# Start-up of the conditioning path: the query embedding, its PSUM evacuation and the first-chunk work shared out among ScalarE, VectorE and GpSimd

A Trainium2 kernel in raw Bass, reviewed for correctness before it was run.

## The reference

~~~python
import numpy as np
import jax
import jax.numpy as jnp
def _softmax(x, axis=-1):
    return jax.nn.softmax(x, axis=axis)
def _gelu(x):
    return jax.nn.gelu(x, approximate=True)
def _silu(x):
    return jax.nn.silu(x)
def _sigmoid(x):
    return jax.nn.sigmoid(x)
def _layernorm(x, axis=-1, eps=1e-05):
    m = jnp.mean(x, axis=axis, keepdims=True)
    v = jnp.var(x, axis=axis, keepdims=True)
    return (x - m) / jnp.sqrt(v + eps)
def _scatter_add(tgt, idx, src, axis=0):
    return tgt.at[idx].add(src)
def _segment_sum(src, seg, n):
    return jax.ops.segment_sum(src, seg, n)
kernel_name = 'mk_adaln_ffn_d1_seqx_r8_f6dec9'
def setup_inputs(seed: int=0):
    np.random.seed(seed)
    _w = jnp.asarray
    def _rec_inputs():
        import jax
        import jax.numpy as jnp
        _rk = jax.random.key(seed)
        x = -8.015e-05 + 0.9999 * jax.random.normal(jax.random.fold_in(_rk, 1), (128, 32, 256), jnp.float32)
        _lenS = 32 - jax.random.randint(jax.random.fold_in(_rk, 7), (128,), 0, max(1, 32 // 4) + 1, jnp.int32)
        _lenS2 = 32 - jax.random.randint(jax.random.fold_in(_rk, 8), (128,), 0, max(1, 32 // 4) + 1, jnp.int32)
        cond_1024 = 0.00191187 + 0.999416 * jax.random.normal(jax.random.fold_in(_rk, 11), (128, 128), jnp.float32)
        return (x, cond_1024)
    x, cond_1024 = _rec_inputs()
    def _L0_cond_setup():
        import jax, jax.numpy as jnp
        import numpy as np
        B, N, V_DIM, Q_DIM = (32, 100, 256, 128)
        key = jax.random.key(seed)
        k1, k2, k3, k4 = jax.random.split(key, 4)
        v = jax.random.normal(k1, (B, N, V_DIM), dtype=jnp.float32)
        q = jax.random.normal(k2, (B, Q_DIM), dtype=jnp.float32)
        W3 = jax.random.normal(k3, (Q_DIM, V_DIM), dtype=jnp.float32) * (1.0 / np.sqrt(Q_DIM))
        b3 = jnp.zeros((V_DIM,), dtype=jnp.float32)
        W2 = jax.random.normal(k4, (V_DIM, V_DIM), dtype=jnp.float32) * (1.0 / np.sqrt(V_DIM))
        b2 = jnp.zeros((V_DIM,), dtype=jnp.float32)
        return {'v': v, 'q': q, 'W3': W3, 'b3': b3, 'W2': W2, 'b2': b2}
    _L0_cond_all = _L0_cond_setup()
    _L0_cond_in = {k: v for k, v in _L0_cond_all.items() if k in ('W3', 'b3', 'W2', 'b2')}
    del _L0_cond_all
    def _L0_ffn_setup():
        import jax, jax.numpy as jnp
        import numpy as np
        B, S, H, I, E, F, K, R, TOPK = (1, 128, 256, 176, 64, 8, 8, 8, 6)
        ISH = 2 * I
        def _fused_linear(x, W, qa, qb, scale, w):
            out = x @ W.T
            a = jnp.einsum('th,krh->tkr', x, qa)
            b = jnp.einsum('tkr,khr->tkh', a, qb)
            mix = jnp.einsum('tkh,tk->th', b, w)
            return out + scale[None, :] * mix
        def _moe_forward(hidden_states, gate_weight, inv_mapping, mask_up_W, gate_W, gate_qa, gate_qb, gate_scale, up_W, up_qa, up_qb, up_scale, down_W, down_qa, down_qb, down_scale, sh_gate_W, sh_up_W, sh_down_W):
            b, s, h = hidden_states.shape
            x = hidden_states.reshape(-1, h)
            T = x.shape[0]
            scores = jax.nn.softmax(x @ gate_weight.T, axis=-1)
            topk_w, topk_idx = jax.lax.top_k(scores, TOPK)
            w_dense = jnp.zeros((T, E), x.dtype).at[jnp.arange(T)[:, None], topk_idx].add(topk_w)
            flat = w_dense[:, inv_mapping]
            scalar = flat.sum(-1)
            soft = jax.nn.softmax(jnp.where(flat == 0, -1000000000.0, flat), axis=-1)
            def expert(muW, gW, gqa, gqb, gs, uW, uqa, uqb, us, dW, dqa, dqb, ds, w):
                xe = x + w @ muW.T
                gate = jax.nn.silu(_fused_linear(xe, gW, gqa, gqb, gs, w))
                up = _fused_linear(xe, uW, uqa, uqb, us, w)
                return _fused_linear(gate * up, dW, dqa, dqb, ds, w)
            outs = jax.vmap(expert, in_axes=(0,) * 13 + (1,))(mask_up_W, gate_W, gate_qa, gate_qb, gate_scale, up_W, up_qa, up_qb, up_scale, down_W, down_qa, down_qb, down_scale, soft)
            y = jnp.einsum('fth,tf->th', outs, scalar).reshape(b, s, h)
            sh = jax.nn.silu(hidden_states @ sh_gate_W.T) * (hidden_states @ sh_up_W.T) @ sh_down_W.T
            return y + sh
        key = jax.random.key(seed)
        ks = jax.random.split(key, 20)
        g = lambda k, shape, s=0.02: jax.random.normal(k, shape, jnp.float32) * s
        return {'hidden_states': jax.random.normal(ks[0], (B, S, H), jnp.float32), 'gate_weight': g(ks[1], (E, H)), 'inv_mapping': jnp.arange(E, dtype=jnp.int32).reshape(F, K), 'mask_up_W': g(ks[2], (F, H, K)), 'gate_W': g(ks[3], (F, I, H)), 'gate_qa': g(ks[4], (F, K, R, H)), 'gate_qb': g(ks[5], (F, K, I, R)), 'gate_scale': jnp.full((F, I), 0.1, jnp.float32), 'up_W': g(ks[6], (F, I, H)), 'up_qa': g(ks[7], (F, K, R, H)), 'up_qb': g(ks[8], (F, K, I, R)), 'up_scale': jnp.full((F, I), 0.1, jnp.float32), 'down_W': g(ks[9], (F, H, I)), 'down_qa': g(ks[10], (F, K, R, I)), 'down_qb': g(ks[11], (F, K, H, R)), 'down_scale': jnp.full((F, H), 0.1, jnp.float32), 'sh_gate_W': g(ks[12], (ISH, H)), 'sh_up_W': g(ks[13], (ISH, H)), 'sh_down_W': g(ks[14], (H, ISH))}
    _L0_ffn_all = _L0_ffn_setup()
    _L0_ffn_in = {k: v for k, v in _L0_ffn_all.items() if k in ('gate_weight', 'inv_mapping', 'mask_up_W', 'gate_W', 'gate_qa', 'gate_qb', 'gate_scale', 'up_W', 'up_qa', 'up_qb', 'up_scale', 'down_W', 'down_qa', 'down_qb', 'down_scale', 'sh_gate_W', 'sh_up_W', 'sh_down_W')}
    del _L0_ffn_all
    return {'x': x, 'cond_1024': cond_1024, 'L0_cond_W3': _L0_cond_in['W3'], 'L0_cond_b3': _L0_cond_in['b3'], 'L0_cond_W2': _L0_cond_in['W2'], 'L0_cond_b2': _L0_cond_in['b2'], 'L0_ffn_gate_weight': _L0_ffn_in['gate_weight'], 'L0_ffn_inv_mapping': _L0_ffn_in['inv_mapping'], 'L0_ffn_mask_up_W': _L0_ffn_in['mask_up_W'], 'L0_ffn_gate_W': _L0_ffn_in['gate_W'], 'L0_ffn_gate_qa': _L0_ffn_in['gate_qa'], 'L0_ffn_gate_qb': _L0_ffn_in['gate_qb'], 'L0_ffn_gate_scale': _L0_ffn_in['gate_scale'], 'L0_ffn_up_W': _L0_ffn_in['up_W'], 'L0_ffn_up_qa': _L0_ffn_in['up_qa'], 'L0_ffn_up_qb': _L0_ffn_in['up_qb'], 'L0_ffn_up_scale': _L0_ffn_in['up_scale'], 'L0_ffn_down_W': _L0_ffn_in['down_W'], 'L0_ffn_down_qa': _L0_ffn_in['down_qa'], 'L0_ffn_down_qb': _L0_ffn_in['down_qb'], 'L0_ffn_down_scale': _L0_ffn_in['down_scale'], 'L0_ffn_sh_gate_W': _L0_ffn_in['sh_gate_W'], 'L0_ffn_sh_up_W': _L0_ffn_in['sh_up_W'], 'L0_ffn_sh_down_W': _L0_ffn_in['sh_down_W']}
def reference(x, cond_1024, L0_cond_W3, L0_cond_b3, L0_cond_W2, L0_cond_b2, L0_ffn_gate_weight, L0_ffn_inv_mapping, L0_ffn_mask_up_W, L0_ffn_gate_W, L0_ffn_gate_qa, L0_ffn_gate_qb, L0_ffn_gate_scale, L0_ffn_up_W, L0_ffn_up_qa, L0_ffn_up_qb, L0_ffn_up_scale, L0_ffn_down_W, L0_ffn_down_qa, L0_ffn_down_qb, L0_ffn_down_scale, L0_ffn_sh_gate_W, L0_ffn_sh_up_W, L0_ffn_sh_down_W):
    import jax
    import jax.numpy as jnp
    def _L0_cond_ref(v, q, W3, b3, W2, b2):
        import jax, jax.numpy as jnp
        import numpy as np
        B, N, V_DIM, Q_DIM = (32, 100, 256, 128)
        q_emb = jax.nn.relu(q @ W3 + b3)
        n = v.shape[1]
        v_sum = jnp.sum(v, axis=1, keepdims=True)
        x = (n * v + v_sum) * q_emb[:, None, :]
        return jax.nn.relu(x @ W2 + b2)
    def _L0_ffn_ref(hidden_states, gate_weight, inv_mapping, mask_up_W, gate_W, gate_qa, gate_qb, gate_scale, up_W, up_qa, up_qb, up_scale, down_W, down_qa, down_qb, down_scale, sh_gate_W, sh_up_W, sh_down_W):
        import jax, jax.numpy as jnp
        import numpy as np
        B, S, H, I, E, F, K, R, TOPK = (1, 128, 256, 176, 64, 8, 8, 8, 6)
        ISH = 2 * I
        def _fused_linear(x, W, qa, qb, scale, w):
            out = x @ W.T
            a = jnp.einsum('th,krh->tkr', x, qa)
            b = jnp.einsum('tkr,khr->tkh', a, qb)
            mix = jnp.einsum('tkh,tk->th', b, w)
            return out + scale[None, :] * mix
        def _moe_forward(hidden_states, gate_weight, inv_mapping, mask_up_W, gate_W, gate_qa, gate_qb, gate_scale, up_W, up_qa, up_qb, up_scale, down_W, down_qa, down_qb, down_scale, sh_gate_W, sh_up_W, sh_down_W):
            b, s, h = hidden_states.shape
            x = hidden_states.reshape(-1, h)
            T = x.shape[0]
            scores = jax.nn.softmax(x @ gate_weight.T, axis=-1)
            topk_w, topk_idx = jax.lax.top_k(scores, TOPK)
            w_dense = jnp.zeros((T, E), x.dtype).at[jnp.arange(T)[:, None], topk_idx].add(topk_w)
            flat = w_dense[:, inv_mapping]
            scalar = flat.sum(-1)
            soft = jax.nn.softmax(jnp.where(flat == 0, -1000000000.0, flat), axis=-1)
            def expert(muW, gW, gqa, gqb, gs, uW, uqa, uqb, us, dW, dqa, dqb, ds, w):
                xe = x + w @ muW.T
                gate = jax.nn.silu(_fused_linear(xe, gW, gqa, gqb, gs, w))
                up = _fused_linear(xe, uW, uqa, uqb, us, w)
                return _fused_linear(gate * up, dW, dqa, dqb, ds, w)
            outs = jax.vmap(expert, in_axes=(0,) * 13 + (1,))(mask_up_W, gate_W, gate_qa, gate_qb, gate_scale, up_W, up_qa, up_qb, up_scale, down_W, down_qa, down_qb, down_scale, soft)
            y = jnp.einsum('fth,tf->th', outs, scalar).reshape(b, s, h)
            sh = jax.nn.silu(hidden_states @ sh_gate_W.T) * (hidden_states @ sh_up_W.T) @ sh_down_W.T
            return y + sh
        return _moe_forward(hidden_states, gate_weight, inv_mapping, mask_up_W, gate_W, gate_qa, gate_qb, gate_scale, up_W, up_qa, up_qb, up_scale, down_W, down_qa, down_qb, down_scale, sh_gate_W, sh_up_W, sh_down_W)
    x = x + _L0_ffn_ref(_L0_cond_ref(x, cond_1024, L0_cond_W3, L0_cond_b3, L0_cond_W2, L0_cond_b2), L0_ffn_gate_weight, L0_ffn_inv_mapping, L0_ffn_mask_up_W, L0_ffn_gate_W, L0_ffn_gate_qa, L0_ffn_gate_qb, L0_ffn_gate_scale, L0_ffn_up_W, L0_ffn_up_qa, L0_ffn_up_qb, L0_ffn_up_scale, L0_ffn_down_W, L0_ffn_down_qa, L0_ffn_down_qb, L0_ffn_down_scale, L0_ffn_sh_gate_W, L0_ffn_sh_up_W, L0_ffn_sh_down_W)
    return x
_drawn_inputs = setup_inputs
def setup_inputs(seed=0):
    import zlib
    import numpy as np
    out = dict(_drawn_inputs(seed))
    spreads = {'L0_cond_b3': (0.0, 0.1),
     'L0_cond_b2': (0.0, 0.8),
     'L0_ffn_gate_scale': (0.10000000149011612, 0.6),
     'L0_ffn_up_scale': (0.10000000149011612, 0.6),
     'L0_ffn_down_scale': (0.10000000149011612, 0.6)}
    factors = {'L0_ffn_mask_up_W': 64.0,
     'L0_ffn_gate_qa': 8.0,
     'L0_ffn_gate_qb': 8.0,
     'L0_ffn_up_qa': 8.0,
     'L0_ffn_up_qb': 8.0,
     'L0_ffn_down_qa': 8.0,
     'L0_ffn_down_qb': 8.0}
    for name, (base, spread) in spreads.items():
        noise = np.random.default_rng([zlib.crc32(name.encode()), seed]).standard_normal(out[name].shape)
        drawn = base * np.exp(spread * noise) if base else spread * noise
        out[name] = jnp.asarray(drawn.astype(out[name].dtype))
    for name, factor in factors.items():
        out[name] = (out[name] * factor).astype(out[name].dtype)
    return out
~~~

## The kernel before

This version passed the check below.

Parts that the change does not touch are left out, as marked.

~~~python
from contextlib import ExitStack, nullcontext
import concourse.bass as bass
from concourse import mybir
F32 = mybir.dt.float32
F32R = mybir.dt.float32r
I32 = mybir.dt.int32
ALU = mybir.AluOpType
ACT = mybir.ActivationFunctionType
AX = mybir.AxisListType.X
P = 128
BATCH, SEQ, H, COND = 128, 32, 256, 128
TOKENS = BATCH * SEQ
CH = 512
NCH = TOKENS // CH
CB = CH // SEQ
TT = CH // P
KH = H // P
E, F, K, R, TOPK = 64, 8, 8, 8, 6
KR = K * R
I = 176
TAIL = I - P
CW = KR + TAIL
ISH = 2 * I
SB = [(0, ISH - 2 * P), (ISH - 2 * P, P), (ISH - P, P)]
ROUTER = slice(P - E // 2, P)
assert SB[0][1] == ROUTER.start
XA, XGA, XC, XUB, XW = 0, P, 2 * P, 2 * P + CW, 3 * P + CW
QB = KH * XW
QGA, QGC, QUC, QUB = QB, QB + P, QB + P + CW, QB + P + 2 * CW
QW = 2 * P + 2 * CW
DN = QB + QW
SPLIT = DN + 2 * H
PIECES = NCH - 2
PW = -(-SPLIT // (2 * PIECES)) * 2
SPLITW = PW * PIECES
ADR = SPLITW
MU = ADR + 2 * KR
RAWW = MU + KH * P
SGW = 3 * 2 * P
BW2, BSG, BSD = 0, KH * H, KH * H + KH * SGW
BOOT = BSD + 3 * H
CONSTS = P + 3
NEG = -1.0e9
GONE = -3.0e38
ABSENT = 3.0e38
# ... lines 46 to 61 left out
def build(nc, xT, condT, W3, vecs, consts, inv, boot, raw_d, scale_d, outT):
    soft_d = nc.dram_tensor("soft_scratch", (NCH * (E + F), CH), F32, kind="Internal").ap()
    packed_d = nc.dram_tensor("packed_scratch", (NCH * 3 * E, CH), F32, kind="Internal").ap()
    with ExitStack() as ctx:
        def sb(name, cols, dt=F32):
            return ctx.enter_context(nc.sbuf_tensor(name, [P, cols], dt))
# ... lines 68 to 87 left out
        unused = sb("unused", KH)
        b3s, b2s = vec[:, 0:KH], vec[:, KH:2 * KH]
        tail2 = sb("tail_hi_lo", CH, F32R)
        RA = sb("arena_r", 16 * CH + 2 * SPLITW, F32R)
        FA = sb("arena_f", 13 * CH)
        used = 2 * KH * CH + CH + 5 * TT * E + TT * (E + F) + TT * E + 2 * CH + TT * 8 + 2 * TT + 2 * TT * F + KH * CB
        LEFT = 13 * CH - used - CH
        (W2s, SGs, SDs, xcs, hSs, sfs) = carve(
            RA, [2 * KH * H, 2 * KH * SGW, 2 * 3 * H, 2 * KH * CH, 3 * 2 * CH, 2 * CH])
        W2s = W2s.rearrange("p (s k m) -> p s k m", s=2, k=KH)
        SGs = SGs.rearrange("p (s k m) -> p s k m", s=2, k=KH)
        SDs = SDs.rearrange("p (s b m) -> p s b m", s=2, b=3)
# ... lines 100 to 107 left out
        lg, ex, rep, wsel, z, st, top = (v.rearrange("p (j e) -> p j e", j=TT)
                                         for v in (lg, ex, rep, wsel, z, st, top))
        W3s, cTs, invs = sS[:, 0:H], sS[:, H:H + BATCH], z[:, 0, :].bitcast(I32)
        invf, invn = ex[:, 0, :], ex[:, 1, :]
        SDraw = FA[:, used:used + 3 * H]
# ... lines 113 to 118 left out
        PS = ctx.enter_context(nc.psum_tensor("ps", [P, 8, CH], F32))
        pC, pA, pB, pG, pad, pa = (PS[:, n, :] for n in range(6))
        pY = PS[:, 6:8, :]
        APK = slice(P - 32, P - 32 + 3 * K)
        TAILS = slice(KR, CW)
        def sem(name):
            return ctx.enter_context(nc.semaphore(name))
        def sems(names):
            return [sem(n) for n in names.split()]
        def pairs(names):
            return [[sem(n + "_even"), sem(n + "_odd")] for n in names.split()]
        (q_in, consts_in, x_in, w2_in, sg_in, sd_in, raw_in, soft_out, y_out) = sems(
            "q_in consts_in x_in w2_in sg_in sd_in raw_in soft_out y_out")
        (inv_f, inv_n, inv_w, inv_c, onehot_ok, q_mm, q_ok, boot_hi, w2_lo, boot_lo, xc_hi0, h_hi0, hf0_ok) = sems(
            "inv_f inv_n inv_w inv_c onehot_ok q_mm q_ok boot_hi w2_lo boot_lo xc_hi0 h_hi0 hf0_ok")
        (vsum_ok, xsum_ok, xc0_ok, xc_ok, xc_hi, xc_lo, h_mm, hf_ok, h_hi, h_lo, rl_zero, rl_cp, tl_mm, lg_ok) = sems(
            "vsum_ok xsum_ok xc0_ok xc_ok xc_hi xc_lo h_mm hf_ok h_hi h_lo rl_zero rl_cp tl_mm lg_ok")
        (top_ok, absent_ok, rep_ok, dl_ok, ex_ok, sm_ok, rs_ok, wsel_ok, wn_ok, wT_mm, wT_cp, fl_mm) = sems(
            "top_ok absent_ok rep_ok dl_ok ex_ok sm_ok rs_ok wsel_ok wn_ok wT_mm wT_cp fl_mm")
# ... lines 138 to 163 left out
        def _(sp):
            sp.dma_start(y[:, :, 0:CH], xT[:, :, 0:CH]).then_inc(x_in, 16)
            sp.dma_start(W3s, W3).then_inc(q_in, 16)
            sp.dma_start(raw[:, BW2:BSG], boot[:, BW2:BSG]).then_inc(w2_in, 16)
            sp.dma_start(raw[:, BSG:BSD], boot[:, BSG:BSD]).then_inc(sg_in, 16)
            sp.dma_start(SDraw, boot[:, BSD:BOOT]).then_inc(sd_in, 16)
            with sp.Fori(1, NCH) as c:
# ... lines 171 to 175 left out
            def load_rest(e):
# ... lines 177 to 179 left out
                sp.dma_start(scb[:, :], bass.AP(row.tensor, row.offset, [[0, P], [1, QW + H]])).then_inc(raw_in, 16)
            sp.wait_ge(boot_hi, 3)
            sp.wait_ge(w2_lo, 1)
            sp.wait_ge(boot_lo, 2)
            load_split(0)
# ... lines 185 to 237 left out
                    continue
                with when(sp, t, (15, 16), more):
                    load_unit(nxt)
                if t == 2:
                    sp.wait_ge(soft_out, 64 * NCH)
                if t in (7, 15):
                    with sp.If(more):
                        next_split(cur.e + 2)
                if t in (8, 16):
                    with sp.If(more):
                        next_rest(cur.e + 1)
            with sp.Fori(0, NCH // 2) as c:
                for p in (0, 1):
                    sp.wait_ge(y_add[p], c + ((F - 1) * NCH // 2 + 1))
                    sp.dma_start(outT[:, :, bass.ds((c * 2 + p) * CH, CH)], y[:, :, bass.ds((c * 2 + p) * CH, CH)]
                                 ).then_inc(y_out, 16)
            sp.wait_ge(y_out, 16 * NCH)
        @block.tensor
        def _(pe):
            def product(out, parts, first=True, last=True):
                for n, (lhsT, rhs) in enumerate(parts):
                    mm = pe.matmul(out, lhsT, rhs, start=first and n == 0, stop=last and n == len(parts) - 1)
                return mm
            def three(w_hi, w_lo, v_hi, v_lo):
                return [(w_hi, v_hi), (w_lo, v_hi), (w_hi, v_lo)]
            pe.wait_ge(q_in, 16 * 3)
            for m in range(KH):
                mm = product(PS[:, 2, m * BATCH:(m + 1) * BATCH], [(W3s[:, m * P:(m + 1) * P], cTs)])
            mm.then_inc(q_mm, 1)
            def h_products(c):
                pe.wait_ge(xc_hi, c + 1)
                pe.wait_ge(xc_lo, c + 1)
                pe.wait_ge(hf_ok, c)
                for m in range(KH):
                    ms = slice(m * P, (m + 1) * P)
                    product(PS[:, m, :], [x for k in range(KH) for x in
                                               three(W2s[:, 0, k, ms], W2s[:, 1, k, ms], xcs[:, 0, k, :], xcs[:, 1, k, :])]).then_inc(h_mm, 1)
            def h_of(c):
                return [[hs[:, s, k, bass.ds(c * CH, CH)] for k in range(KH)] for s in (0, 1)]
            pe.wait_ge(boot_hi, 1)
            pe.wait_ge(w2_lo, 1)
            h_products(0)
            pe.wait_ge(consts_in, 16 * 2)
            pe.wait_ge(onehot_ok, 1)
            pe.wait_ge(boot_hi, 3)
            pe.wait_ge(boot_lo, 2)
            def shared_up(c, b):
                hh, hl = h_of(c)
                pe.wait_ge(s_mul, c * 3 + b)
                if b == 1:
                    pe.wait_ge(rl_cp, c + 1)
                for g in (0, 1):
                    ms = slice((2 * b + g) * P, (2 * b + g + 1) * P)
                    mm = product(PS[:, 4 + g, :], [x for k in range(KH) for x in
                                                     three(SGs[:, 0, k, ms], SGs[:, 1, k, ms], hh[k], hl[k])])
                mm.then_inc(sg_mm, 1)
            def shared_down(c, b):
                n = SB[b][1]
# ... lines 296 to 299 left out
                for m in range(KH):
                    ms = slice(m * P, (m + 1) * P)
                    mm = product(PS[:, 6 + m, :], three(SDs[0:n, 0, b, ms], SDs[0:n, 1, b, ms],
                                                        hSs[0:n, b, 0, :], hSs[0:n, b, 1, :]),
                                 first=b == 0, last=b == 2)
                mm.then_inc(sy_mm, 1)
            def gather(c):
                pe.wait_ge(wT_cp, c + 1)
                for j in range(TT // 2):
                    mm = product(PS[:, 3, (TT // 2 + j) * P:(TT // 2 + j + 1) * P],
                                 [(wTs[:, j * P:(j + 1) * P], onehot[:, :])])
                mm.then_inc(fl_mm, 1)
            def groups_to_rows(c):
                pe.wait_ge(soft_ok, c + 1)
                pe.wait_ge(tot_ok, c + 1)
                pe.wait_ge(sT_cp, c)
                for j in range(TT):
                    mm = pe.transpose(PS[0:E + F, 2, j * P:(j + 1) * P], st[:, j, :], eye)
                mm.then_inc(sT_mm, 1)
            def g_products(e, bank):
                pe.wait_ge(raw_in, e * 48 + 48)
                pe.wait_ge(a3_ok, e)
                pe.wait_ge(g3g_ok, e)
                pe.wait_ge(g3u_ok, e)
                product(bank[:, 0:XW], [(raw[:, MU + k * P:MU + (k + 1) * P], raw[:, k * XW:(k + 1) * XW])
                                        for k in range(KH)]).then_inc(g_mm, 1)
            def phase1(c, first, last):
# ... lines 327 to 335 left out
                for j in range(TT):
                    mm = pe.transpose(PS[:, 3, j * P:(j + 1) * P], RLs[:, j * P:(j + 1) * P], eye)
                mm.then_inc(tl_mm, 1)
                shared_up(c, 1)
                if last:
# ... lines 341 to 353 left out
                for j in range(TT // 2):
                    mm = pe.transpose(PS[:, 3, j * P:(j + 1) * P], wsel[:, 2 * j:2 * j + 2, :], eye)
                mm.then_inc(wT_mm, 1)
            chunks(pe, phase1)
            def w(n, s, at, width=P, rows=slice(0, P)):
# ... lines 359 to 363 left out
            def adapters_in(n, fresh):
# ... lines 365 to 368 left out
                pe.wait_ge(ap_ok[1 - n.p], n.last)
                product(pa, from_h(n, XA), last=False)
                pe.wait_ge(pka_in[n.p], n.same * 16 + 16)
                product(pa, [(A3[APK, n.w, :], Xg[n.p][APK, :])], first=False).then_inc(a_mm[n.p], 1)
            def down_adapter(n, fresh):
                if fresh:
# ... lines 375 to 380 left out
                pe.wait_ge(ad_sum[1 - n.p], n.last)
                product(pad, [(ADt[0:CW, n.w, 1, :], tail2[0:CW, :]),
                              (ADt[:, n.w, 0, :], Ahi[n.p]), (ADt[:, n.w, 0, :], Alo[n.p])]).then_inc(ad_mm[n.p], 1)
            def gate_up(n, fresh, starting=False):
# ... lines 385 to 388 left out
                pe.wait_ge(mulC[1 - n.p], n.last)
                product(pC[0:CW, :], from_h(n, XC, CW), last=False)
                pe.wait_ge(vg_hi[n.p], n.now)
                pe.wait_ge(vg_lo[n.p], n.now)
# ... lines 393 to 397 left out
                up = slice(KR, P)
                product(pC[0:CW, :], [
                    (w(n, 0, QGC, CW), Vg[n.p]), (w(n, 1, QGC, CW, packed), Xg[n.p][packed, :]),
                    (w(n, 0, QUC, CW), Vu[n.p]), (w(n, 1, QUC, CW, up), Xu[n.p][up, :])],
# ... lines 402 to 404 left out
                pe.wait_ge(silA[1 - n.p], n.last)
                product(pA, from_h(n, XGA) + [(w(n, 0, QGA), Vg[n.p]), (w(n, 1, QGA, P, packed), Xg[n.p][packed, :])]
                        ).then_inc(gA_mm[n.p], 1)
                if starting:
                    pe.wait_ge(sT_cp, NCH)
                pe.wait_ge(mulA[1 - n.p], n.last)
                product(pB, from_h(n, XUB) + [(w(n, 0, QUB), Vu[n.p]), (w(n, 1, QUB), Xu[n.p])]
                        ).then_inc(gB_mm[n.p], 1)
            def down(n):
                pe.wait_ge(y_add[1 - n.p], n.last)
                for m in range(KH):
                    dA = DN + m * P
                    product(pY[:, m, :], three(w(n, 0, dA), w(n, 1, dA), Ahi[n.p], Alo[n.p]), last=False)
                pe.wait_ge(hiC[n.p], n.now)
                pe.wait_ge(loC[n.p], n.now)
# ... lines 420 to 422 left out
                for m in range(KH):
                    dR = DN + H + m * P
                    mm = product(pY[:, m, :], three(w(n, 0, dR, P, r), w(n, 1, dR, P, r), Rhi[n.p][r, :], Rlo[n.p][r, :]),
                                 first=False)
                mm.then_inc(y_mm[n.p], 1)
            for prev, cur, nxt, (t, _j), more in steps(pe):
                if prev is None:
                    pe.wait_ge(s_mul, 3 * NCH)
                    adapters_in(cur, True)
                    gather(NCH - 1)
                    shared_down(NCH - 1, 2)
                    adapters_in(nxt, False)
                    gate_up(cur, True, starting=True)
                    pe.wait_ge(z_all, NCH)
                    pe.wait_ge(tot_ok, NCH)
                    g_products(1, pG)
                    continue
                with when(pe, t, (15, 16), more):
                    adapters_in(nxt, t in (7, 15))
                down_adapter(prev, t in (1, 9))
                with when(pe, t, (16,), more):
                    gate_up(cur, t in (8, 16))
                down(prev)
                if t in (8, 16):
                    with pe.If(more):
                        g_products(cur.e + 1, pG)
        @block.scalar
        def _(act):
            def copy(out, in_):
                return act.activation(out, in_, ACT.Copy)
            def load_silu():
                act.activation(unused[:, :], b2s, ACT.Silu)
            act.dma_start(cTs, condT).then_inc(q_in, 16)
            act.dma_start(vec[:, :], vecs).then_inc(q_in, 16)
            act.dma_start(cst[:, :], consts).then_inc(consts_in, 16)
            act.dma_start(invs, bass.AP(inv.tensor, 0, [[0, P], [1, E]])).then_inc(consts_in, 16)
            act.wait_ge(w2_in, 16)
            copy(W2s[:, 0].rearrange("p k m -> p (k m)"), raw[:, BW2:BSG]).then_inc(boot_hi, 1)
            def condition_high(c):
                act.wait_ge(xc0_ok, c + 1)
                act.wait_ge(xc_ok, c + 1)
                act.wait_ge(h_mm, c * KH)
                copy(xcs[:, 0], xc).then_inc(xc_hi, 1)
            def h_high(c):
                act.wait_ge(h_hi, c)
                act.wait_ge(h_lo, c)
                for m in range(KH):
                    act.wait_ge(h_mm, c * KH + m + 1)
                    last = act.activation(hf[:, m, :], PS[:, m, :], ACT.Relu, bias=b2s[:, m:m + 1])
                last.then_inc(hf_ok, 1)
                act.wait_ge(hf_ok, c + 1)
                copy(hs[:, 0, :, bass.ds(c * CH, CH)], hf).then_inc(h_hi, 1)
            act.wait_ge(xc0_ok, 1)
            copy(xcs[:, 0, 0], xc[:, 0]).then_inc(xc_hi0, 1)
            act.wait_ge(xc_ok, 1)
            copy(xcs[:, 0, 1], xc[:, 1]).then_inc(xc_hi, 1)
            act.wait_ge(sg_in, 16)
            copy(SGs[:, 0].rearrange("p k m -> p (k m)"), raw[:, BSG:BSD]).then_inc(boot_hi, 1)
            act.wait_ge(sd_in, 16)
            copy(SDs[:, 0].rearrange("p b m -> p (b m)"), SDraw).then_inc(boot_hi, 1)
            for m in range(KH):
                act.wait_ge(h_mm, m + 1)
                act.activation(hf[:, m, :], PS[:, m, :], ACT.Relu, bias=b2s[:, m:m + 1]
                               ).then_inc((hf0_ok, hf_ok)[m], 1)
                act.wait_ge((hf0_ok, hf_ok)[m], 1)
                copy(hs[:, 0, m, 0:CH], hf[:, m, :]).then_inc((h_hi0, h_hi)[m], 1)
            load_silu()
            act.wait_ge(boot_hi, 3)
            act.wait_ge(boot_lo, 2)
            def shared_silu(c, b):
                n = SB[b][1]
                act.wait_ge(sg_mm, c * 3 + b + 1)
                act.wait_ge(s_mul, c * 3 + b)
                act.activation(sS[0:n, :], PS[0:n, 4, :], ACT.Silu).then_inc(s_sil, 1)
            def shared_high(c, b, first):
                n = SB[b][1]
# ... lines 499 to 502 left out
            def routed_rows(c):
                act.wait_ge(wT_mm, c + 1)
                act.wait_ge(fl_mm, c)
                copy(wTs, PS[:, 3, 0:TT * E]).then_inc(wT_cp, 1)
            def groups_exp(c):
                act.wait_ge(z_sub, c + 1)
                act.activation(z, z, ACT.Exp).then_inc(z_exp, 1)
            def group_rows(c):
                act.wait_ge(sT_mm, c + 1)
                act.wait_ge(soft_out, c * 64)
                act.wait_ge(s_lo, c)
                copy(sTs[0:E + F, :], PS[0:E + F, 2, :]).then_inc(sT_cp, 1)
            def group_rows_high(c):
                act.wait_ge(sT_cp, c + 1)
# ... lines 517 to 523 left out
            def phase1(c, first, last):
# ... lines 525 to 528 left out
                act.wait_ge(rl_zero, 1)
                copy(RLs[0:E // 2, :], PS[ROUTER, 4, :])
                copy(RLs[E // 2:E, :], PS[ROUTER, 5, :]).then_inc(rl_cp, 1)
                if not last:
                    condition_high(c + 1)
# ... lines 534 to 608 left out
                        g_high(cur.e + 1)
        @block.vector
        def _(dve):
            sub = ALU.subtract
            def condition_sums(c):
                xs = y[:, :, bass.ds(c * CH, CH)].rearrange("p k (b s) -> p k b s", s=SEQ)
                dve.wait_ge(x_in, c * 16 + 16)
                dve.wait_ge(xsum_ok, c)
                dve.tensor_reduce(vs.rearrange("p (k b) -> p k b", k=KH), xs, AX, ALU.add).then_inc(vsum_ok, 1)
            def condition_xsum(c):
                xs = y[:, :, bass.ds(c * CH, CH)].rearrange("p k (b s) -> p k b s", s=SEQ)
                dve.wait_ge(vsum_ok, c + 1)
                dve.wait_ge(xc_hi, c)
                dve.wait_ge(xc_lo, c)
                for k in reversed(range(KH)):
                    last = dve.scalar_tensor_tensor(
                        xc[:, k, :].rearrange("p (b s) -> p b s", s=SEQ), xs[:, k], float(SEQ),
                        vs[:, k * CB:(k + 1) * CB].unsqueeze(2).broadcast_to([P, CB, SEQ]), ALU.mult, ALU.add)
                last.then_inc(xsum_ok, 1)
            def condition_q(c, k, ok):
                dve.wait_ge(xsum_ok, c + 1)
                dve.wait_ge(q_ok, 1)
                v = xc[:, k, :].rearrange("p (b s) -> p b s", s=SEQ)
                qc = q[:, k, bass.ds(c * CB, CB)].unsqueeze(2).broadcast_to([P, CB, SEQ])
                dve.tensor_tensor(v, v, qc, ALU.mult).then_inc(ok, 1)
            condition_sums(0)
            condition_xsum(0)
            dve.wait_ge(q_in, 16 * 3)
            dve.wait_ge(q_mm, 1)
            for m in range(KH):
                last = dve.tensor_scalar(q[:, m, :], PS[:, 2, m * BATCH:(m + 1) * BATCH], b3s[:, m:m + 1], 0.0,
                                         ALU.add, ALU.max)
            last.then_inc(q_ok, 1)
            condition_q(0, 0, xc0_ok)
            condition_q(0, 1, xc_ok)
            dve.wait_ge(boot_hi, 1)
            dve.tensor_tensor(W2s[:, 1].rearrange("p k m -> p (k m)"), raw[:, BW2:BSG],
                              f32(W2s[:, 0].rearrange("p k m -> p (k m)")), sub).then_inc(w2_lo, 1)
            dve.wait_ge(xc_hi0, 1)
            dve.tensor_tensor(xcs[:, 1, 0], xc[:, 0], f32(xcs[:, 0, 0]), sub)
            dve.wait_ge(xc_hi, 1)
            dve.tensor_tensor(xcs[:, 1, 1], xc[:, 1], f32(xcs[:, 0, 1]), sub).then_inc(xc_lo, 1)
            dve.wait_ge(consts_in, 16 * 2)
            dve.tensor_copy(invf, invs).then_inc(inv_f, 1)
            dve.wait_ge(inv_f, 1)
            dve.tensor_scalar(invn, invf, 0.0, float(E), ALU.is_lt, ALU.mult).then_inc(inv_n, 1)
            dve.wait_ge(inv_n, 1)
            dve.tensor_tensor(invf, invf, invn, ALU.add).then_inc(inv_w, 1)
            dve.wait_ge(inv_w, 1)
            dve.tensor_scalar(invf, invf, 0.0, float(E - 1), ALU.max, ALU.min).then_inc(inv_c, 1)
            dve.wait_ge(inv_c, 1)
            for n in (0, 1):
                last = dve.tensor_scalar(onehot[:, n * E:(n + 1) * E], invf, rowno[:, n:n + 1], None, ALU.is_equal)
            last.then_inc(onehot_ok, 1)
            dve.wait_ge(h_hi0, 1)
            dve.tensor_tensor(hs[:, 1, 0, 0:CH], hf[:, 0], f32(hs[:, 0, 0, 0:CH]), sub)
            dve.wait_ge(h_hi, 1)
            dve.tensor_tensor(hs[:, 1, 1, 0:CH], hf[:, 1], f32(hs[:, 0, 1, 0:CH]), sub).then_inc(h_lo, 1)
            def shared_mul(c, b):
                n = SB[b][1]
                dve.wait_ge(s_sil, c * 3 + b + 1)
                dve.wait_ge(s_ahi, c * 3 + b)
                dve.wait_ge(s_alo, c * 3 + b)
                dve.tensor_tensor(mS[0:n, :], PS[0:n, 5, :], sS[0:n, :], ALU.mult).then_inc(s_mul, 1)
            def by_group(v):
                return v.rearrange("p j (f k) -> p (j f) k", k=K)
            def groups_masked(c):
                flat = PS[:, 3, TT * E:2 * TT * E].rearrange("p (j e) -> p j e", j=TT)
                dve.wait_ge(fl_mm, c + 1)
                dve.wait_ge(soft_ok, c)
                dve.tensor_scalar(z, flat, 0.0, NEG, ALU.is_equal, ALU.mult).then_inc(z_neg, 1)
                dve.wait_ge(sT_mm, c)
                dve.tensor_reduce(st[:, :, E:E + F], flat.rearrange("p j (f k) -> p j f k", k=K), AX, ALU.add
                                  ).then_inc(tot_ok, 1)
                dve.wait_ge(z_neg, c + 1)
                dve.tensor_tensor(z, z, flat, ALU.add).then_inc(z_all, 1)
            def groups_less_max(c):
                dve.wait_ge(z_all, c + 1)
                dve.tensor_reduce(gm, by_group(z), AX, ALU.max).then_inc(gm_ok, 1)
                dve.wait_ge(gm_ok, c + 1)
                dve.tensor_tensor(by_group(z), by_group(z), gm.unsqueeze(2).broadcast_to([P, TT * F, K]), sub
                                  ).then_inc(z_sub, 1)
            def groups_normalised(c):
                dve.wait_ge(z_exp, c + 1)
                dve.tensor_reduce(gs, by_group(z), AX, ALU.add).then_inc(gs_ok, 1)
                dve.wait_ge(gs_ok, c + 1)
                dve.reciprocal(gs, gs).then_inc(gr_ok, 1)
# ... lines 696 to 700 left out
            def shared_add(c):
                yc = y[:, :, bass.ds(c * CH, CH)]
                dve.wait_ge(sy_mm, c * 3 + 3)
                dve.tensor_tensor(yc, yc, pY, ALU.add).then_inc(sy_add, 1)
            def g_rows(rows, e, out, cols, ok, bank):
                dve.wait_ge(g_hi, e + 1)
                dve.scalar_tensor_tensor(out[rows, :], f32(Gh[rows, cols]), lomask[rows, :], bank[rows, cols],
                                         ALU.mult, ALU.add).then_inc(ok, 1)
            low, high = slice(0, 3 * K), slice(KR, KR + 3 * K)
            def g_adapters(e, wp, bank=pG):
# ... lines 711 to 715 left out
            def phase1(c, first, last):
# ... lines 717 to 720 left out
                if not last:
                    condition_xsum(c + 1)
                    condition_q(c + 1, 0, xc0_ok)
                if not first:
                    groups_masked(c - 1)
# ... lines 726 to 728 left out
                dve.wait_ge(rep_ok, c)
                dve.tensor_copy(lg, PS[:, 3, :].rearrange("p (j s) -> p j s", j=TT)[:, :, 0:E]).then_inc(lg_ok, 1)
                dve.wait_ge(lg_ok, c + 1)
                if not first:
                    groups_less_max(c - 1)
                for j in range(TT):
                    mx = dve.max(top[:, j, :], lg[:, j, :])
                mx.then_inc(top_ok, 1)
                dve.wait_ge(top_ok, c + 1)
# ... lines 738 to 740 left out
                dve.wait_ge(wsel_ok, c)
                dve.tensor_tensor(ex, lg, top[:, :, 0:1].broadcast_to([P, TT, E]), sub).then_inc(dl_ok, 1)
                for j in range(TT):
                    mr = dve.match_replace(rep[:, j, :], top[:, j, :], lg[:, j, :], GONE)
# ... lines 745 to 748 left out
                dve.wait_ge(ex_ok, c + 1)
                dve.tensor_reduce(sm, ex, AX, ALU.add).then_inc(sm_ok, 1)
                dve.wait_ge(sm_ok, c + 1)
                dve.reciprocal(rs, sm).then_inc(rs_ok, 1)
# ... lines 753 to 775 left out
            def adapters_low(n):
                g, u = slice(0, KR), slice(KR, P)
                dve.wait_ge(gB_mm[n.p], n.same)
                dve.wait_ge(vg_hi[n.p], n.now)
                dve.tensor_tensor(Vg[n.p][u, :], ap[g, :], f32(Vg[n.p][g, :]), sub).then_inc(vg_lo[n.p], 1)
                dve.wait_ge(vu_hi[n.p], n.now)
                dve.tensor_tensor(Vu[n.p][g, :], ap[u, :], f32(Vu[n.p][u, :]), sub).then_inc(vu_lo[n.p], 1)
            def add_y(n):
                yc = y[:, :, bass.ds(n.c * CH, CH)]
                dve.wait_ge(y_mm[n.p], n.now)
                dve.wait_ge(y_add[1 - n.p], n.last)
                dve.tensor_tensor(yc, yc, pY, ALU.add).then_inc(y_add[n.p], 1)
            for prev, cur, nxt, (t, _j), more in steps(dve):
                if prev is None:
# ... lines 790 to 799 left out
                if prev is not None:
# ... lines 801 to 803 left out
                    dve.wait_ge(ad_lo[1 - n.p], n.last)
                    dve.tensor_tensor(adp[0:KR, :], pad[0:KR, :], adc[0:KR, :], ALU.add).then_inc(ad_sum[n.p], 1)
                    dve.wait_ge(ad_sum[n.p], n.now)
                    dve.wait_ge(wdn_in[n.p], n.same * 16 + 16)
                    dve.tensor_tensor(adp[0:KR, :], adp[0:KR, :], wdn[n.p][0:KR, :], ALU.mult).then_inc(adp_ok[n.p], 1)
                    dve.wait_ge(ad_hi[n.p], n.now)
                    dve.tensor_tensor(Rlo[n.p][0:KR, :], adp[0:KR, :], f32(Rhi[n.p][0:KR, :]), sub
                                      ).then_inc(ad_lo[n.p], 1)
                with when(dve, t, (15, 16), more):
# ... lines 813 to 820 left out
                with when(dve, t, (16,), more):
                    n = cur
                    dve.wait_ge(scC[n.p], n.now)
                    dve.wait_ge(hiC[1 - n.p], n.last)
                    dve.wait_ge(thiC[1 - n.p], n.last)
                    dve.wait_ge(loC[1 - n.p], n.last)
                    dve.tensor_tensor(mC[TAILS, :], pC[TAILS, :], sC[TAILS, :], ALU.mult).then_inc(mulC[n.p], 1)
                    dve.wait_ge(hiC[n.p], n.now)
                    dve.wait_ge(y_mm[n.p], n.same)
                    dve.tensor_tensor(Rlo[n.p][TAILS, :], mC[TAILS, :], f32(Rhi[n.p][TAILS, :]), sub
                                      ).then_inc(loC[n.p], 1)
                    dve.wait_ge(scA[n.p], n.now)
                    dve.wait_ge(gB_mm[n.p], n.now)
                    dve.wait_ge(hiA[1 - n.p], n.last)
                    dve.wait_ge(loA[1 - n.p], n.last)
                    dve.tensor_tensor(mA, pB, sA, ALU.mult).then_inc(mulA[n.p], 1)
                    dve.wait_ge(hiA[n.p], n.now)
                    dve.tensor_tensor(Alo[n.p], mA, f32(Ahi[n.p]), sub).then_inc(loA[n.p], 1)
                if prev is not None:
                    add_y(prev)
                if prev is None:
                    g_adapters(1, 1)
                    dve.wait_ge(soft_out, 64 * NCH)
                if t in (8, 16):
                    with dve.If(more):
                        g_adapters(cur.e + 1, 1 - cur.w)
        @block.gpsimd
        def _(pool):
            sub = ALU.subtract
            pool.memset(RLs, 0.0).then_inc(rl_zero, 1)
            def condition(c):
                pool.wait_ge(q_ok, 1)
                pool.wait_ge(xsum_ok, c + 1)
                v = xc[:, 1, :].rearrange("p (b s) -> p b s", s=SEQ)
                qc = q[:, 1, bass.ds(c * CB, CB)].unsqueeze(2).broadcast_to([P, CB, SEQ])
                pool.tensor_tensor(v, v, qc, ALU.mult).then_inc(xc_ok, 1)
                pool.wait_ge(xc_hi, c + 1)
                pool.tensor_tensor(xcs[:, 1], xc, f32(xcs[:, 0]), sub).then_inc(xc_lo, 1)
            def h_low(c):
                pool.wait_ge(h_hi, c + 1)
                cols = bass.ds(c * CH, CH)
                pool.tensor_tensor(hs[:, 1, :, cols], hf, f32(hs[:, 0, :, cols]), sub).then_inc(h_lo, 1)
            def fold(e):
                pool.wait_ge(raw_in, e * 48 + 48)
                pool.tensor_tensor(raw[:, QB:QB + QW], raw[:, QB:QB + QW], scb[:, 0:QW], ALU.mult).then_inc(foldQ, 1)
                r = raw[0:KR, DN + H:DN + 2 * H]
                pool.tensor_tensor(r, r, scb[0:KR, QW:QW + H], ALU.mult).then_inc(foldR, 1)
            def piece(e, wp, z, before):
                cols = bass.ds(z * PW, PW)
                pool.wait_ge(foldQ, e + 1)
                pool.wait_ge(foldR, e + 1)
                if before is not None:
                    pool.wait_ge(y_mm[1], before)
                pool.tensor_copy(Wt[wp][:, 0, cols], raw[:, cols]).then_inc(piece_hi, 1)
                pool.wait_ge(piece_hi, e * PIECES + z + 1)
                pool.tensor_tensor(Wt[wp][:, 1, cols], raw[:, cols], f32(Wt[wp][:, 0, cols]), sub).then_inc(piece_lo, 1)
            def adapter_weights(e, wp):
                src = raw[:, ADR:MU].rearrange("p (k m) -> p k m", k=2)
                pool.tensor_copy(ADt[:, wp, :, 0:KR], src).then_inc(adw_hi, 1)
                pool.wait_ge(adw_hi, e + 1)
                pool.tensor_tensor(ADt[:, wp, :, KR:P], src, f32(ADt[:, wp, :, 0:KR]), sub).then_inc(adw_lo, 1)
            pool.wait_ge(boot_hi, 2)
            pool.tensor_tensor(SGs[:, 1].rearrange("p k m -> p (k m)"), raw[:, BSG:BSD],
                               f32(SGs[:, 0].rearrange("p k m -> p (k m)")), sub).then_inc(boot_lo, 1)
            pool.wait_ge(boot_hi, 3)
            pool.tensor_tensor(SDs[:, 1].rearrange("p b m -> p (b m)"), SDraw,
                               f32(SDs[:, 0].rearrange("p b m -> p (b m)")), sub).then_inc(boot_lo, 1)
            def shared_low(c, b):
                n = SB[b][1]
                pool.wait_ge(s_ahi, c * 3 + b + 1)
                pool.tensor_tensor(hSs[0:n, b, 1, :], mS[0:n, :], f32(hSs[0:n, b, 0, :]), sub).then_inc(s_alo, 1)
            def group_rows_low(c):
                pool.wait_ge(s_hi, c + 1)
                pool.wait_ge(soft_out, c * 64)
                pool.tensor_tensor(sfs[0:E, 1, :], sTs[0:E, :], f32(sfs[0:E, 0, :]), sub).then_inc(s_lo, 1)
            def phase1(c, first, last):
                if last:
                    adapter_weights(0, 0)
                else:
                    condition(c + 1)
                shared_low(c, 0)
                if not first and not last:
                    piece(0, 0, c - 1, None)
                shared_low(c, 1)
                if not last:
                    h_low(c + 1)
                else:
                    pool.wait_ge(sg_mm, 3 * NCH)
                    for p in (0, 1):
                        pool.memset(f32(Xu[p][0:KR, :]), 0.0).then_inc(zeros_ok, 1)
                shared_low(c, 2)
                if first:
                    fold(0)
                else:
                    group_rows_low(c - 1)
            chunks(pool, phase1)
            pool.memset(f32(tail2[:, :]), 0.0).then_inc(zeros_ok, 1)
            pool.wait_ge(sT_mm, NCH)
            pool.wait_ge(fl_mm, NCH)
            pool.memset(sC, 0.0).then_inc(zeros_ok, 1)
            pool.wait_ge(zeros_ok, 4)
            for prev, cur, nxt, (t, j), more in steps(pool):
                with when(pool, t, (16,), more):
                    pool.wait_ge(scl_in[cur.p], cur.same * 16 + 16)
                    pool.wait_ge(silC[cur.p], cur.now)
                    pool.tensor_tensor(sC, sC, scl[cur.p], ALU.mult).then_inc(scC[cur.p], 1)
                    if prev is None:
# ... lines 928 to 944 left out
def kernel(x, cond_1024, L0_cond_W3, L0_cond_b3, L0_cond_W2, L0_cond_b2, L0_ffn_gate_weight, L0_ffn_inv_mapping,
# ... lines 946 to 960 left out
    boot = np.zeros((P, BOOT), f)
    boot[:, BW2:BSG] = tiles(np.asarray(L0_cond_W2)).reshape(P, -1)
    sg = boot[:, BSG:BSD].reshape(P, KH, 3, 2, P)
    for g, w in enumerate((L0_ffn_sh_gate_W, L0_ffn_sh_up_W)):
        for b, (at, n) in enumerate(SB):
            sg[:, :, b, g, 0:n] = tiles(T(w))[:, :, at:at + n]
        sg[:, :, 0, g, ROUTER] = tiles(T(L0_ffn_gate_weight))[:, :, g * E // 2:(g + 1) * E // 2]
    boot[:, BSG:BSD] = sg.reshape(P, -1)
    sd = T(L0_ffn_sh_down_W)
    for b, (at, n) in enumerate(SB):
# ... lines 971 to 1023 left out
    args = [nc.dram_tensor(n, a.shape, mybir.dt.from_np(a.dtype), kind="ExternalInput").ap() for n, a in arrays.items()]
    out = nc.dram_tensor("out_T", (P, KH, TOKENS), F32, kind="ExternalOutput").ap()
    build(nc, *args, out)
    got = run(nc, [arrays], core_ids=[0]).results[0]["out_T"]
    return got.transpose(2, 1, 0).reshape(BATCH, SEQ, H)
~~~

## The change

The start-up chain on VectorE is shortened. The bias and ReLU of the query embedding move to ScalarE as one activation per half, each released as soon as its matmul is done. The second half of chunk 0's conditioning product and the low part of W2 move to GpSimd, which was idle at that point. VectorE keeps the sums, the first half of the product and the low parts of xc, so the first h products should start earlier.

~~~diff
--- before.py
+++ after.py
@@ -261,10 +261,9 @@
             def three(w_hi, w_lo, v_hi, v_lo):
                 return [(w_hi, v_hi), (w_lo, v_hi), (w_hi, v_lo)]
             pe.wait_ge(q_in, 16 * 3)
             for m in range(KH):
-                mm = product(PS[:, 2, m * BATCH:(m + 1) * BATCH], [(W3s[:, m * P:(m + 1) * P], cTs)])
-            mm.then_inc(q_mm, 1)
+                product(PS[:, 2, m * BATCH:(m + 1) * BATCH], [(W3s[:, m * P:(m + 1) * P], cTs)]).then_inc(q_mm, 1)
             def h_products(c):
                 pe.wait_ge(xc_hi, c + 1)
                 pe.wait_ge(xc_lo, c + 1)
                 pe.wait_ge(hf_ok, c)
@@ -455,8 +454,13 @@
             act.dma_start(cTs, condT).then_inc(q_in, 16)
             act.dma_start(vec[:, :], vecs).then_inc(q_in, 16)
             act.dma_start(cst[:, :], consts).then_inc(consts_in, 16)
             act.dma_start(invs, bass.AP(inv.tensor, 0, [[0, P], [1, E]])).then_inc(consts_in, 16)
+            act.wait_ge(q_in, 16 * 3)
+            for m in range(KH):
+                act.wait_ge(q_mm, m + 1)
+                last = act.activation(q[:, m, :], PS[:, 2, m * BATCH:(m + 1) * BATCH], ACT.Relu, bias=b3s[:, m:m + 1])
+            last.then_inc(q_ok, 1)
             act.wait_ge(w2_in, 16)
             copy(W2s[:, 0].rearrange("p k m -> p (k m)"), raw[:, BW2:BSG]).then_inc(boot_hi, 1)
             def condition_high(c):
                 act.wait_ge(xc0_ok, c + 1)
@@ -632,19 +636,9 @@
                 qc = q[:, k, bass.ds(c * CB, CB)].unsqueeze(2).broadcast_to([P, CB, SEQ])
                 dve.tensor_tensor(v, v, qc, ALU.mult).then_inc(ok, 1)
             condition_sums(0)
             condition_xsum(0)
-            dve.wait_ge(q_in, 16 * 3)
-            dve.wait_ge(q_mm, 1)
-            for m in range(KH):
-                last = dve.tensor_scalar(q[:, m, :], PS[:, 2, m * BATCH:(m + 1) * BATCH], b3s[:, m:m + 1], 0.0,
-                                         ALU.add, ALU.max)
-            last.then_inc(q_ok, 1)
             condition_q(0, 0, xc0_ok)
-            condition_q(0, 1, xc_ok)
-            dve.wait_ge(boot_hi, 1)
-            dve.tensor_tensor(W2s[:, 1].rearrange("p k m -> p (k m)"), raw[:, BW2:BSG],
-                              f32(W2s[:, 0].rearrange("p k m -> p (k m)")), sub).then_inc(w2_lo, 1)
             dve.wait_ge(xc_hi0, 1)
             dve.tensor_tensor(xcs[:, 1, 0], xc[:, 0], f32(xcs[:, 0, 0]), sub)
             dve.wait_ge(xc_hi, 1)
             dve.tensor_tensor(xcs[:, 1, 1], xc[:, 1], f32(xcs[:, 0, 1]), sub).then_inc(xc_lo, 1)
@@ -847,14 +841,15 @@
         @block.gpsimd
         def _(pool):
             sub = ALU.subtract
             pool.memset(RLs, 0.0).then_inc(rl_zero, 1)
-            def condition(c):
+            def condition_q(c):
                 pool.wait_ge(q_ok, 1)
                 pool.wait_ge(xsum_ok, c + 1)
                 v = xc[:, 1, :].rearrange("p (b s) -> p b s", s=SEQ)
                 qc = q[:, 1, bass.ds(c * CB, CB)].unsqueeze(2).broadcast_to([P, CB, SEQ])
                 pool.tensor_tensor(v, v, qc, ALU.mult).then_inc(xc_ok, 1)
+            def condition_low(c):
                 pool.wait_ge(xc_hi, c + 1)
                 pool.tensor_tensor(xcs[:, 1], xc, f32(xcs[:, 0]), sub).then_inc(xc_lo, 1)
             def h_low(c):
                 pool.wait_ge(h_hi, c + 1)
@@ -878,8 +873,12 @@
                 src = raw[:, ADR:MU].rearrange("p (k m) -> p k m", k=2)
                 pool.tensor_copy(ADt[:, wp, :, 0:KR], src).then_inc(adw_hi, 1)
                 pool.wait_ge(adw_hi, e + 1)
                 pool.tensor_tensor(ADt[:, wp, :, KR:P], src, f32(ADt[:, wp, :, 0:KR]), sub).then_inc(adw_lo, 1)
+            condition_q(0)
+            pool.wait_ge(boot_hi, 1)
+            pool.tensor_tensor(W2s[:, 1].rearrange("p k m -> p (k m)"), raw[:, BW2:BSG],
+                               f32(W2s[:, 0].rearrange("p k m -> p (k m)")), sub).then_inc(w2_lo, 1)
             pool.wait_ge(boot_hi, 2)
             pool.tensor_tensor(SGs[:, 1].rearrange("p k m -> p (k m)"), raw[:, BSG:BSD],
                                f32(SGs[:, 0].rearrange("p k m -> p (k m)")), sub).then_inc(boot_lo, 1)
             pool.wait_ge(boot_hi, 3)
@@ -896,9 +895,10 @@
             def phase1(c, first, last):
                 if last:
                     adapter_weights(0, 0)
                 else:
-                    condition(c + 1)
+                    condition_q(c + 1)
+                    condition_low(c + 1)
                 shared_low(c, 0)
                 if not first and not last:
                     piece(0, 0, c - 1, None)
                 shared_low(c, 1)
~~~

## The check

The check is the build for the chip, then a run in the instruction-level simulator with its race detector on. The run must end, and the outputs must be finite and agree with the reference within bounds. The ways it can end:

A. it passes
B. a data race: two accesses to the same memory (SBUF, PSUM or DRAM) that nothing orders, a PSUM bank conflict among them
C. a semaphore race: a wait that different increments can meet, or an increment or clear that is not ordered with a wait and can change what the wait sees
D. deadlock or hang: instructions wait on each other for ever, whether the build finds the cycle, the simulator stops, or the run times out
E. NaN or inf turns up in an output or on the way
F. wrong values: finite, but they differ from the reference by more than the check allows
G. a read of memory that was never written or still holds another tile's data, or an access out of bounds
H. the build refuses the kernel: no space, an operand or instruction that the hardware rules do not allow, or a check of the builder such as low-precision accumulation
I. the chip stops the program with an error

## The review, before the run

**PSUM bank 2 at start-up (most risk).** `PS` is `[P, 8, CH]` in fp32 with `CH = 512`, so `PS[:, 2, :]` is exactly one 2 KiB bank. The two query products go to `PS[:, 2, m * BATCH:(m + 1) * BATCH]`: columns 0:128 for m=0 and 128:256 for m=1. Both cover all 128 partitions, hence all four quadrants of the same bank.

Before, `mm.then_inc(q_mm, 1)` fired once, after m=1, and the reader waited for it. PE had therefore finished with bank 2 before anything read it.

Now each product increments `q_mm`, and ScalarE does `act.wait_ge(q_mm, m + 1)`. At m=0 it waits for 1 and then reads `PS[:, 2, 0:128]`. Nothing orders that read against PE's second product into `PS[:, 2, 128:256]`. PE issues the second product with no wait between the two, and ScalarE waits for 2 only before its own second activation.

The bytes are disjoint, but the bank and quadrants are the same. The Trainium skill's PSUM page says that TensorE writing and ScalarE reading one bank and quadrant together is a collision even at disjoint columns. It also says accesses should be guarded by bank, not by address.

The overlap in time is plausible too. The m=1 product starts right behind m=0, at about the moment the first increment releases ScalarE.

The h path uses the same per-half release safely, because `h_products` writes `PS[:, m, :]`, a separate bank per half. The shared path also keeps engines apart by quadrant: `ROUTER` is 96:128 and `SB[0][1]` is 96. The query halves have neither separation.

**Semaphore counts.**
- `q_mm`: two increments, waits for 1 and 2, PE the only producer. Safe.
- `q_in`: three DMAs make 48. ScalarE waits for 48 before reading `b3s`. Safe.
- `q_ok`: one increment on the last activation, which completes after the first on the same engine. VectorE and GpSimd both wait for 1.
- `xc_ok`: GpSimd now makes every increment, one for chunk 0 and one per `condition_q(c + 1)`. VectorE's increment is gone, so the total is unchanged.
- `w2_lo`: still one increment. PE and SP wait for 1.

**Buffers.**
- `xc[:, 1]`: VectorE writes the sum (`xsum_ok`), GpSimd multiplies (`xc_ok`), ScalarE copies (`xc_hi`), and VectorE subtracts after `xc_hi >= 1`. Ordered through the chain.
- `xc[:, 0]`: VectorE `xc0_ok`, ScalarE `xc_hi0`, VectorE. Ordered.
- `raw[:, BW2:BSG]`: GpSimd reads it after `boot_hi >= 1`, which follows `w2_in` on ScalarE. SP waits for `w2_lo` before loading over it. Safe.
- `W3s` and `cTs` alias `sS`. Their PE reads come long before the first `sg_mm` that lets ScalarE write `sS`.
- Later use of bank 2 in `groups_to_rows` comes after ScalarE's query reads through `boot_hi`.

**Deadlock.** ScalarE's query work needs only DMAs and PE. GpSimd needs `q_ok` and `xsum_ok`, then `boot_hi`. ScalarE's wait for `xc_ok` comes after its first `boot_hi` increment, and GpSimd makes `xc_ok` before waiting for `boot_hi`. No cycle.

**Numerics and operands.** `Relu(x + b3)` with a `[P, 1]` bias equals the old add and max. The GpSimd operands are all in SBUF. The W2 subtraction has the same form and dtypes as the existing `SGs` one. `condition_low` is the second part of the old function, unchanged in the loop.

**Least trust:** the per-half `.then_inc(q_mm, 1)` together with `act.wait_ge(q_mm, m + 1)` on one shared bank. A pass would need the detector to look at bytes alone.

A 8%, B 86%, C 1%, D 1%, E 0.5%, F 1%, G 1%, H 1%, I 0.5%.

Forecast: B.

## The result

The version failed with a data race.

~~~text
PsumBankConflict: PSUM bank conflict (core 0): Activation READ(ps) and the earlier PE WRITE(ps) both use PSUM bank 2, partitions 0-31, and nothing orders them: the earlier instruction is PE instruction #2 and engine Activation is only synchronized with PE instructions through #1. Two engines may not access one 2048-byte PSUM bank within the same 32-partition quadrant at the same time, reads included and whether or not their bytes overlap (here partitions 0-127 on PE and 0-127 on Activation): the bank is one single-ported RAM per partition and the hardware does not arbitrate. On trn2 the NEFF runs to completion and NRT reports TRAINIUM_NC_ERROR_TYPE_PSUM_COLLISION (NRT_EXEC_COMPLETED_WITH_ERR, code 1004), a colliding read can return corrupted data and a colliding Activation or DVE write is mostly dropped; measured for every pairing of a PE write, an Activation read or write and a DVE read or write in one block, clean across quadrants and across banks. Order the two with a semaphore wait, or put them on different banks. (neuron-cc's scheduler fences such pairs, in a pass concourse does not run; Tile serializes the accesses to each PSUM bank.)
Prior Instruction I-620 :  PE Matmult out=[dt.float32@ps_set+1152:[[4096, 128], [1, 128]]] in=[dt.float32@arena_f_set+4640:[[6656, 128], [1, 128]], dt.float32@arena_f_set+4512:[[6656, 128], [1, 128]]] start_tensor_calc=True stop_tensor_calc=True tile_size=(128, 128) tile_position=(0, 0)  update:S[q_mm]++1
Current Instruction I-1980 : ACT Activation wait:S[q_mm]>=1 out=[dt.float32@q_emb_set:[[256, 128], [1, 128]]] in=[dt.float32@ps_set+1024:[[4096, 128], [1, 128]], dt.float32@vectors_set:[[4, 128], [1, 1]], 1, 0] func=ActivationFunctionType.Relu 
~~~

## The repair

A later version passed the same check. Against the failing version:

~~~diff
--- before.py
+++ after.py
@@ -256,19 +256,20 @@
         def _(pe):
             def product(out, parts, first=True, last=True):
                 for n, (lhsT, rhs) in enumerate(parts):
                     mm = pe.matmul(out, lhsT, rhs, start=first and n == 0, stop=last and n == len(parts) - 1)
                 return mm
             def three(w_hi, w_lo, v_hi, v_lo):
                 return [(w_hi, v_hi), (w_lo, v_hi), (w_hi, v_lo)]
             pe.wait_ge(q_in, 16 * 3)
             for m in range(KH):
-                product(PS[:, 2, m * BATCH:(m + 1) * BATCH], [(W3s[:, m * P:(m + 1) * P], cTs)]).then_inc(q_mm, 1)
+                mm = product(PS[:, 2, m * BATCH:(m + 1) * BATCH], [(W3s[:, m * P:(m + 1) * P], cTs)])
+            mm.then_inc(q_mm, 1)
             def h_products(c):
                 pe.wait_ge(xc_hi, c + 1)
                 pe.wait_ge(xc_lo, c + 1)
                 pe.wait_ge(hf_ok, c)
                 for m in range(KH):
                     ms = slice(m * P, (m + 1) * P)
                     product(PS[:, m, :], [x for k in range(KH) for x in
                                                three(W2s[:, 0, k, ms], W2s[:, 1, k, ms], xcs[:, 0, k, :], xcs[:, 1, k, :])]).then_inc(h_mm, 1)
             def h_of(c):
@@ -450,20 +451,20 @@
             def copy(out, in_):
                 return act.activation(out, in_, ACT.Copy)
             def load_silu():
                 act.activation(unused[:, :], b2s, ACT.Silu)
             act.dma_start(cTs, condT).then_inc(q_in, 16)
             act.dma_start(vec[:, :], vecs).then_inc(q_in, 16)
             act.dma_start(cst[:, :], consts).then_inc(consts_in, 16)
             act.dma_start(invs, bass.AP(inv.tensor, 0, [[0, P], [1, E]])).then_inc(consts_in, 16)
             act.wait_ge(q_in, 16 * 3)
+            act.wait_ge(q_mm, 1)
             for m in range(KH):
-                act.wait_ge(q_mm, m + 1)
                 last = act.activation(q[:, m, :], PS[:, 2, m * BATCH:(m + 1) * BATCH], ACT.Relu, bias=b3s[:, m:m + 1])
             last.then_inc(q_ok, 1)
             act.wait_ge(w2_in, 16)
             copy(W2s[:, 0].rearrange("p k m -> p (k m)"), raw[:, BW2:BSG]).then_inc(boot_hi, 1)
             def condition_high(c):
                 act.wait_ge(xc0_ok, c + 1)
                 act.wait_ge(xc_ok, c + 1)
                 act.wait_ge(h_mm, c * KH)
                 copy(xcs[:, 0], xc).then_inc(xc_hi, 1)
~~~

## Which parts matter

Each of these was run through the same check:

- only the part of the repair at lines 265 to 265 (from `product(PS[:, 2, m * BATCH:(m + 1) * BATCH], [(W3s[:, m * P:(m + 1) * `) of the failing version: deadlocked ("DeadlockException: Deadlock detected! / simulate(): machine quiescent with 28 timeline(s) still parked — deadlock: /   core 0 I-1982: parked on SemWait { wait: SyncWait { sync_type: semaphore, id: 114, ant_name: Some("q_mm"), wait_mode: sem_ge_imm, wait_value: Some(2), wait_reg: None }, receive_overhead_ns: 8 }")
- only the part of the repair at lines 459 to 460 (from `for m in range(KH):`) of the failing version: failed with a data race, as before

## Why

**The fault.** `PS` is `[P, 8, CH]` in fp32 with `CH = 512`, so `PS[:, 2, :]` is one 2048-byte bank. Both halves of the query embedding go to that bank: columns 0:128 for m=0 and 128:256 for m=1, on all 128 partitions.

The change put an increment on each half:

`product(PS[:, 2, m * BATCH:(m + 1) * BATCH], [...]).then_inc(q_mm, 1)`

ScalarE takes the halves one by one with `act.wait_ge(q_mm, m + 1)`.

The order of events follows from these lines. PE issues the m=0 product and then the m=1 product with no wait between them. When m=0 completes, `q_mm` is 1 and ScalarE's first activation may read columns 0:128. Nothing makes that read come after the m=1 write. ScalarE waits for 2 only before its second activation.

The offsets in the message identify the pair. The ScalarE read at `ps_set+1024` is 2 × 512, which is m=0, and it carries `wait:S[q_mm]>=1`. The PE write at `ps_set+1152` is 2 × 512 + 128, which is m=1. ScalarE is "only synchronized with PE instructions through #1", and the write is #2. The bytes are disjoint, but the bank and the quadrants are the same, and that is the unit the check uses.

Before the change there was one increment, after m=1. VectorE waited for it and then read both halves, so PE had finished with the bank.

**The repair.** It restores the single increment, `mm.then_inc(q_mm, 1)` after the loop, and replaces the wait in ScalarE's loop with one `act.wait_ge(q_mm, 1)` ahead of it. Every ScalarE read of bank 2 now follows the m=1 product. The m=0 product is covered too, because matmuls complete in program order (Trainium skill, the TensorE page). The missing order is now present, so this is a cure and not a silenced check. The price is that the first half is no longer released early.

**Both parts are needed, as the runs show.**

- With only the PE part, `q_mm` is raised once in the printed code. In code order, PE makes that increment after its second product. ScalarE passes its wait for 1 and then parks at m=1 on `wait_value: Some(2)`. No later instruction in the printed code raises `q_mm`, and the run shows that the wait was not met. `q_ok`, which comes after that wait, is never raised, and the code holds VectorE and GpSimd behind `q_ok`. The tool reports 28 parked timelines; the excerpt shows only the one.
- With only the ScalarE part, `q_mm` still rises after m=0, so a wait for 1 still passes too early, and the run raced as before. Here the second activation also loses its wait for the m=1 product, so its own input would be unordered. The excerpt does not say which pair the tool named in that run.

Keeping the two increments and placing one `act.wait_ge(q_mm, 2)` before ScalarE's loop should also order the reads (not run). Giving each half its own bank, which the message itself offers, would not order them but should remove the conflict between these two accesses (not run).

**Not involved.** The repair leaves alone the ReLU on ScalarE, the W2 low part on GpSimd, GpSimd's `condition_q(0)` and the split into `condition_q` and `condition_low`. The passing version contains them all.

**Not settled.** The message establishes a missing order. It does not show whether the two accesses overlapped in simulated time, nor how much of the hoped-for speed survives the repair.

## On a chip

Yes, it can do harm: the tool message and the Trainium skill's PSUM page both say that a PE write and a ScalarE read in one bank and quadrant are not arbitrated, that the read can return corrupted data, and that the run ends with code 1004. A corrupted read would put wrong query embeddings into `q`. Whether these two instructions would overlap on a given run is not shown, though by the code the second product directly follows the one that releases the read.

## The review in hindsight

The review was right in both the letter and the place. The deciding step was to turn the shape of `PS` into banks: it found that both halves lie in one 2 KiB bank across all four quadrants. It then asked what orders the m=0 read against the m=1 write, and answered that "PE issues the second product with no wait between the two".

Comparing with the h path, which looks alike but writes `PS[:, m, :]`, separated a safe per-half release from the unsafe one. The review counted `q_mm` as two increments against waits for 1 and 2 and called it safe. That holds for the counts, and it was kept apart from the question of the bank. Nothing in the result contradicts its other checks.

## What to carry to other kernels

When one completion signal is split into several so that a consumer can start early, check which PSUM bank and quadrants each piece occupies, not only which bytes. If a later piece shares the bank and any quadrant with an earlier one, check what orders each read of the earlier piece against the write of the later one; here the repair made the reads wait for the last piece. Change the increments and the waits together: here one side alone deadlocked, and the other side alone still raced.
